# Degree counting on GpSimd split into two bf16 tables, with its semaphores, add order and fold matmuls

A Trainium2 kernel in raw Bass, reviewed for correctness before it was run.

## The reference

~~~python
import numpy as np
import jax
import jax.numpy as jnp
def _softmax(x, axis=-1):
    return jax.nn.softmax(x, axis=axis)
def _gelu(x):
    return jax.nn.gelu(x, approximate=True)
def _silu(x):
    return jax.nn.silu(x)
def _sigmoid(x):
    return jax.nn.sigmoid(x)
def _layernorm(x, axis=-1, eps=1e-05):
    m = jnp.mean(x, axis=axis, keepdims=True)
    v = jnp.var(x, axis=axis, keepdims=True)
    return (x - m) / jnp.sqrt(v + eps)
def _scatter_add(tgt, idx, src, axis=0):
    return tgt.at[idx].add(src)
def _segment_sum(src, seg, n):
    return jax.ops.segment_sum(src, seg, n)
kernel_name = 'mk_gnn_resnorm_d2_gnn_r16_531f1e'
def setup_inputs(seed: int=0):
    np.random.seed(seed)
    _w = jnp.asarray
    def _rec_inputs():
        import jax
        import jax.numpy as jnp
        _gk = jax.random.key(seed)
        x = -0.000202 + 1 * jax.random.normal(jax.random.fold_in(_gk, 1), (6250, 64), jnp.float32)
        src = jax.random.randint(jax.random.fold_in(_gk, 2), (200000,), 0, 6250, jnp.int32)
        dst = jax.random.randint(jax.random.fold_in(_gk, 3), (200000,), 0, 6250, jnp.int32)
        _o = jnp.argsort(dst, stable=True)
        src = src[_o]
        dst = dst[_o]
        edge_attr3_2x64 = jax.random.uniform(jax.random.fold_in(_gk, 12), (200000, 2, 64), jnp.float32, 0.0, 1)
        return (x, src, dst, edge_attr3_2x64)
    x, src, dst, edge_attr3_2x64 = _rec_inputs()
    def _L0_gnn_setup():
        import jax, jax.numpy as jnp
        import numpy as np
        BETA = 0.2
        GAMMA = 0.95
        N_NODES = 6250
        N_EDGES = 100000
        D = 64
        key = jax.random.key(seed)
        k1, k2, k3, k4 = jax.random.split(key, 4)
        z = jax.random.normal(k1, (N_NODES, D), dtype=jnp.float32)
        e = jax.random.uniform(k2, (N_EDGES, 2, D), dtype=jnp.float32)
        src = jax.random.randint(k3, (N_EDGES,), 0, N_NODES, dtype=jnp.int64)
        dst = jax.random.randint(k4, (N_EDGES,), 0, N_NODES, dtype=jnp.int64)
        return {'z': z, 'e': e, 'src': src, 'dst': dst}
    _L0_gnn_all = _L0_gnn_setup()
    _L0_gnn_in = {k: v for k, v in _L0_gnn_all.items() if k in ()}
    del _L0_gnn_all
    def _L1_gnn_setup():
        import jax, jax.numpy as jnp
        import numpy as np
        N_NODES = 3125
        N_EDGES = 25000
        FEAT = 64
        HEADS = 4
        key = jax.random.key(seed)
        k = jax.random.split(key, 7)
        x = jax.random.normal(k[0], (N_NODES, FEAT), dtype=jnp.float32)
        edge_index = jax.random.randint(k[1], (2, N_EDGES), 0, N_NODES, dtype=jnp.int32)
        s = 1.0 / np.sqrt(FEAT)
        Wq = jax.random.normal(k[2], (HEADS, FEAT, FEAT), dtype=jnp.float32) * s
        Wk = jax.random.normal(k[3], (HEADS, FEAT, FEAT), dtype=jnp.float32) * s
        Wv = jax.random.normal(k[4], (HEADS, FEAT, FEAT), dtype=jnp.float32) * s
        Wout = jax.random.normal(k[5], (FEAT, FEAT), dtype=jnp.float32) * s
        return {'x': x, 'Wq': Wq, 'Wk': Wk, 'Wv': Wv, 'Wout': Wout, 'edge_index': edge_index}
    _L1_gnn_all = _L1_gnn_setup()
    _L1_gnn_in = {k: v for k, v in _L1_gnn_all.items() if k in ('Wq', 'Wk', 'Wv', 'Wout')}
    del _L1_gnn_all
    return {'x': x, 'src': src, 'dst': dst, 'edge_attr3_2x64': edge_attr3_2x64, 'L1_gnn_Wq': _L1_gnn_in['Wq'], 'L1_gnn_Wk': _L1_gnn_in['Wk'], 'L1_gnn_Wv': _L1_gnn_in['Wv'], 'L1_gnn_Wout': _L1_gnn_in['Wout']}
def reference(x, src, dst, edge_attr3_2x64, L1_gnn_Wq, L1_gnn_Wk, L1_gnn_Wv, L1_gnn_Wout):
    import jax
    import jax.numpy as jnp
    def _L0_gnn_ref(z, e, src, dst):
        import jax, jax.numpy as jnp
        import numpy as np
        BETA = 0.2
        GAMMA = 0.95
        N_NODES = 6250
        N_EDGES = 100000
        D = 64
        n = z.shape[0]
        zmax = jnp.max(z, axis=-1, keepdims=True)
        e0 = e[:, 0, :]
        e1 = e[:, 1, :]
        q = GAMMA * zmax[src] * e1 + e0
        sum_q = jax.ops.segment_sum(q, dst, num_segments=n)
        sum_ac = jax.ops.segment_sum(e1, dst, num_segments=n)
        z_new = BETA * z + (1.0 - BETA) * sum_q / (sum_ac + 1e-06)
        deg = jax.ops.segment_sum(jnp.ones(dst.shape, dtype=z.dtype), dst, num_segments=n)
        return jnp.where(deg[:, None] > 0, z_new, z)
    def _L1_gnn_ref(x, Wq, Wk, Wv, Wout, edge_index):
        import jax, jax.numpy as jnp
        import numpy as np
        N_NODES = 3125
        N_EDGES = 25000
        FEAT = 64
        HEADS = 4
        sender, receiver = (edge_index[0], edge_index[1])
        n = x.shape[0]
        scale = x.shape[1] ** (-0.5)
        Q = jnp.einsum('nf,hfd->hnd', x, Wq)
        K = jnp.einsum('nf,hfd->hnd', x, Wk)
        V = jnp.einsum('nf,hfd->hnd', x, Wv)
        s = jnp.einsum('hef,hef->eh', Q[:, receiver], K[:, sender]) * scale
        m = jax.ops.segment_max(s, receiver, num_segments=n)
        p = jnp.exp(s - m[receiver])
        denom = jax.ops.segment_sum(p, receiver, num_segments=n)
        alpha = p / denom[receiver]
        msg = alpha.T[:, :, None] * V[:, sender]
        agg = jax.vmap(lambda mh: jax.ops.segment_sum(mh, receiver, num_segments=n))(msg)
        out = jnp.nan_to_num(agg.mean(axis=0))
        return x + out @ Wout
    edge_index = jnp.stack([src, dst])
    x = _layernorm(x + _L0_gnn_ref(x, edge_attr3_2x64, src, dst), axis=-1)
    x = _layernorm(x + _L1_gnn_ref(x, L1_gnn_Wq, L1_gnn_Wk, L1_gnn_Wv, L1_gnn_Wout, edge_index), axis=-1)
    return x
_drawn_inputs = setup_inputs
def setup_inputs(seed=0):
    import zlib
    import numpy as np
    out = dict(_drawn_inputs(seed))
    spreads = {}
    factors = {}
    for name, (base, spread) in spreads.items():
        noise = np.random.default_rng([zlib.crc32(name.encode()), seed]).standard_normal(out[name].shape)
        drawn = base * np.exp(spread * noise) if base else spread * noise
        out[name] = jnp.asarray(drawn.astype(out[name].dtype))
    for name, factor in factors.items():
        out[name] = (out[name] * factor).astype(out[name].dtype)
    return out
~~~

## The kernel before

This version passed the check below.

Parts that the change does not touch are left out, as marked.

~~~python
from contextlib import ExitStack
import numpy as np
import concourse.bass as bass
from concourse import mybir
ALU = mybir.AluOpType
ACT = mybir.ActivationFunctionType
F32 = mybir.dt.float32
BF16 = mybir.dt.bfloat16
I32 = mybir.dt.int32
AX_X = mybir.AxisListType.X
P = 128
CPP = 4
CH = P * CPP
BETA, GAMMA = 0.2, 0.95
MASKED = -1.0e30
NO_MAX = 1.0e25
FMAX = 3.4028234663852886e38
def gnn_resnorm_kernel(nc, x, src, dst, edge, Wq, Wk, Wv, Wout, out):
    N, D = x.shape
    E = src.shape[0]
    H = Wq.shape[0]
    NB = -(-N // P)
    NPAD = NB * P
    GN = P // H // 2
    NG = NPAD // GN
    NW = NG // 2
    WPB = P // (2 * GN)
    HP = P // 2
    D2 = 2 * D
    EW = D2 + 1
    FULL = E // CH
    SJ = 2 * CPP
    SC = P * SJ
    NS = -(-E // SC)
    TAIL = (E - (NS - 1) * SC) // CPP
    S1 = 7
    UN = 28
    HEAD = UN
    RQ = 7
    W = 24
    QT = 32
    LANES = NB
    S2 = 8
    SB = 3
# ... lines 45 to 47 left out
    NCH = FULL + 1
    NC = -(-NCH // S2) * S2
    NBL = NC // S2
    EPAD = NC * CH
    TP_ = NC // CPP
    assert NS % UN == 0 and UN % S1 == 0 and UN % HB4 == 0 and NS % 2 == 0 and HEAD > 3 and HB4 * SJ * 2 * W + CH <= S2 * CPP * D and SJ * NB + 4 * W <= CH and UN % (4 * RQ) == 0 and 0 < TAIL <= P and (E - (NS - 1) * SC) % CPP == 0 and NC % CPP == 0
    assert NS * SC == EPAD and 2 * TP_ == NS and (NCH - H2) % U2 == 0 and NBL > SB and E - FULL * CH > 0 and (E - FULL * CH) % CPP == 0 and 2 * W <= D and TP_ % 16 == 2 and NS % 4 == 0
    UG = -(-NB // 4)
    assert NB % 4 == 1
    LAST = N - (NB - 1) * P
    ctx = ExitStack()
    with ctx:
        def sb(name, shape, dt=F32):
            return ctx.enter_context(nc.sbuf_tensor(name, shape, dt))
        def pb(name):
            return ctx.enter_context(nc.psum_tensor(name, [P, 512], F32))
        def sem(name):
            return ctx.enter_context(nc.semaphore(name))
        dst_turned = nc.dram_tensor("dst_turned", [EPAD], F32, kind="Internal").ap()
        codes_dram = nc.dram_tensor("codes_dram", [3, EPAD + 4 * SC], BF16, kind="Internal").ap()
        x1_dram = nc.dram_tensor("x1_dram", [NPAD, D], F32, kind="Internal").ap()
        visits_dram = nc.dram_tensor("visits_dram", [7 * NC], I32, kind="Internal").ap()
        big = sb("big", [P, (NW + 1) * P])
        AN = NPAD + 2 * W
        ta = (NW + 1) * P - 2 * AN
        acc = big[:, ta:ta + 2 * AN].rearrange("p (q n) -> p q n", q=2)
        t0 = 0
        e_sb = [big[:, t0 + k * SC:t0 + (k + 1) * SC].rearrange("p (h c e) -> p h c e", h=2, c=CPP) for k in range(S1)]
        RE = CPP * CH
# ... lines 77 to 82 left out
        dst_low = big[0:TP_, t1 + RE:t1 + 2 * RE]
        tmp = big[:, t1:t1 + NB * D]
        U = big[0:D, :]
        assert t1 + 2 * RE <= ta and 3 * RE <= S1 * SC and NB * D <= 2 * RE
        x1 = sb("x1", [P, NB * D])
        x1v = x1[:, :].rearrange("p (b d) -> p b d", d=D)
        tmpv = tmp[:, :].rearrange("p (b d) -> p b d", d=D)
        stat = sb("stat", [P, 4 * NB])
        ident = sb("ident", [P, P])
        lohi = sb("lohi", [TP_, 4 * CPP])
        lohi_i = sb("lohi_i", [TP_, 12 * CPP], I32)
        wide = sb("wide", [TP_, 2 * CPP])
        wide_i = sb("wide_i", [TP_, 2 * CPP], I32)
        visits = sb("visits", [1, 7 * NC + 4], I32)
        words = sb("words", [TP_, 4 * CPP], I32)
        wv = sb("wv", [P, H, D])
        wo = sb("wo", [P, D])
        A = sb("A", [P, H, D])
        present_w = sb("present_w", [P, NB])
        eps = sb("eps", [P, 1])
        O = sb("O", [P, (NW + 1) * D])
        l_st = sb("l_st", [P, NW + 1])
        nm_st = sb("nm_st", [P, NW + 1])
        present = O[:, 0:AN]
        o1 = AN
        rel_all = O[:, o1:o1 + (NS + 2) * SJ].rearrange("p (s j) -> p s j", j=SJ)
        rel = rel_all[:, 0:NS, :]
        o2 = o1 + (NS + 2) * SJ
        o3 = o2 + (NS + 2) * SJ // 2
        hi_col = O[:, o2:o3].bitcast(BF16).rearrange("p (s j) -> p s j", j=SJ)
        rows = [O[:, o3 + k * CH:o3 + (k + 1) * CH].bitcast(BF16) for k in range(RQ)]
        assert o3 + RQ * CH <= (NW + 1) * D
        HB = RE // 2
        row_a, row_b, sq_a, row_q = (O[0:TP_, k * HB:(k + 1) * HB].bitcast(BF16) for k in range(4))
        dst_raw = O[0:TP_, 4 * HB:4 * HB + RE].bitcast(I32)
        assert 4 * HB + RE <= AN
        XS = sb("XS", [P, S2 * CPP * D])
        hi_i = XS[0:TP_, 0:RE].bitcast(I32)
        hz = [XS[:, k * SJ * 2 * W:(k + 1) * SJ * 2 * W].rearrange("p (j w) -> p j w", j=SJ) for k in range(HB4)]
        dst_bs = sb("dst_bs", [P, 4 * CH], I32)
        dst_b = [big[D:96, k * S2 * CH:(k + 1) * S2 * CH] for k in range(SB)]
        idx2 = [dst_bs[:, 3 * CH + k * S2 * CPP:3 * CH + (k + 1) * S2 * CPP] for k in range(SB)]
        assert SB * S2 * CH <= ta and SB * S2 * CPP <= CH
        dst_perm = big[0:TP_, t1 + RE:t1 + 2 * RE]
        XT = [sb(f"XT{k}", [96, CH]) for k in range(2)] + [dst_bs[0:96, 0:CH].bitcast(F32)]
        wq, wk, wqT, wkT = (XT[k][0:D, a:a + H * D].rearrange("f (h d) -> f h d", h=H) for k in range(2) for a in (0, H * D))
        Ubuf = [sb(f"Ubuf{k}", [96, P]) for k in range(3)]
        win_ids = sb("win_ids", [96, NG])
        row_j = sb("row_j", [96, 2])
# ... lines 132 to 134 left out
        PTX = PmX
# ... lines 136 to 141 left out
        rsumX = sb("rsumX", [P, 1])
        rmax = sb("rmax", [P, 2])
        cur = sb("cur", [P, 2])
        nm_old = sb("nm_old", [P, 2])
        alpha = sb("alpha", [P, 2])
        rsum = sb("rsum", [P, 2])
        near = [t.bitcast(BF16) for t in (dst_bs[:, 0:CH], dst_bs[:, CH:2 * CH], XS[:, S2 * CPP * D - CH:S2 * CPP * D], dst_bs[:, 3 * CH:4 * CH])]
        picked = PmPT[:, :].rearrange("p (s e) -> p s e", s=2)[:, :, 0:SJ * LANES]
        HH = SJ * LANES // 2
        hi_hot = [t.bitcast(BF16) for t in (PmX[:, 0:2 * HH], big[:, t1 + 2 * RE:t1 + 2 * RE + 2 * HH])]
        assert t1 + 2 * RE + 2 * HH <= ta
        table3 = sb("table3", [P, 3, LANES], BF16)
        code_w = sb("code_w", [P, P], BF16)
        code_t = big[:, t1 + RE:t1 + RE + P]
        code_c = sb("code_c", [P, 4])
        code_i = sb("code_i", [P, 3], I32)
        lane_ids = dst_bs[:, 2 * CH:2 * CH + HH].bitcast(BF16)
        win_rel = sb("win_rel", [P, W])
        zm = [sb(f"zm{k}", [P, 2 * SJ]) for k in range(2)]
        hzp = [XS[:, k * SJ * 4 * W:(k + 1) * SJ * 4 * W].rearrange("p (j w) -> p j w", w=2 * W) for k in range(2)]
        relX = sb("relX", [P, SJ])
        part2 = dst_bs[:, 2 * CH + HH:2 * CH + HH + 8 * W].bitcast(F32)
        part1 = dst_bs[:, 2 * CH + HH + 8 * W:2 * CH + HH + 12 * W].bitcast(F32)
        assert HH + 12 * W <= CH
        ones = sb("ones", [P, 1])
        TB = 4
        GW = 4 * D
        TG = -(-NB // TB)
        TW = TB * D
        sum_e = [XS[:, k * GW:(k + 1) * GW] for k in range(2)]
        ratio = [XS[:, (2 + k) * GW:(3 + k) * GW] for k in range(3)]
        sum_q = [XS[:, (5 + k) * GW:(6 + k) * GW] for k in range(3)]
        sq1 = [Pm[:, k * GW:(k + 1) * GW] for k in range(2)]
        xt1 = [PT[:, k * GW:(k + 1) * GW] for k in range(2)]
        OT = [XS[:, k * 2 * CH:(k + 1) * 2 * CH] for k in range(2)]
        agg = [Pm[:, k * TW:(k + 1) * TW] for k in range(2)]
        aggT = [PT[:, k * TW:(k + 1) * TW] for k in range(2)]
        eqm = PmX[:, 0:TW].bitcast(mybir.dt.uint32)
        sqr = [big[:, k * TW:(k + 1) * TW] for k in range(2)]
        psA, psS, psS1, psT = (pb(n) for n in ("psA", "psS", "psS1", "psT"))
        psVX = ctx.enter_context(nc.psum_tensor("psVX", [P, 1024], F32))
        psV, psX = psVX[:, 0:512], psVX[:, 512:1024]
        psM, psN = (pb(n) for n in ("psM", "psN"))
        zpair = psVX[:, :].rearrange("p (s e) -> p s e", s=2)[:, :, 0:SJ * LANES]
        psSc = (psS, psS1)
        psVc = (psV, psM)
        psXc = (psX, psN)
        psO = ((psA, psS), (psS1, psT))
        psQ = (psV, psX)
# ... lines 191 to 194 left out
        turn_banks = (psA, psS1, psV, psM)
        fold_a, fold_b = (psA, psS1), (psS, psT)
        u_turn, u_banks = (psX, psN), ((psV, psM), (psS1, psT))
        s_dstt, s_dsts, s_x, s_w, s_dall, s_sall, s_vst, s_vld, s_codes, s_coded = (
# ... lines 199 to 206 left out
        lr1 = [sem(f"rows_loaded{k}") for k in range(RQ)]
        (b_done, oh_done, z_done, hi_done, sel_done, zm_done, hot_done, hz_done, seg_done, add_done, deg_read, deg_done,
         deg_t, summed, half_added) = (
            sem(n) for n in ("distances_done", "near_done", "lanes_done", "hi_hot_done", "picked_done", "zm_done", "hot_done",
                             "hz_done", "seg_done", "add_done", "deg_read", "deg_done", "deg_part", "deg_summed", "half_added"))
        s_max, s_pass, s_passd, s_passp, s_moved = (sem(n) for n in ("passes_known", "pass_over", "pass_summed", "pass_counted", "span_moved"))
        s_all1, s_fold, s_zero = (sem(n) for n in ("sums_complete", "folded", "state_zeroed"))
        g_e, g_q, g_ratio, g_prod, g_diff, g_mid, g_sq, g_var, g_dev, g_inv = (
# ... lines 215 to 261 left out
        def _(sp):
            LR = E - (TP_ - 1) * RE
            TM = TP_ // 16 * 16
# ... lines 265 to 294 left out
            sp.wait_ge(s_vst, 65)
            sp.dma_start(visits[0:1, 0:7 * NC], visits_dram.rearrange("(a n) -> a n", a=1)).then_inc(s_vld, 32)
            def load_rows(g, slot):
                for q in range(4):
                    sp.dma_start(rows[slot][q * QT:q * QT + 3, :].rearrange("r (u e) -> r u e", u=2),
                                 codes_dram[:, bass.ds(g * 4 * SC, 4 * SC)].rearrange("r (u q e) -> r u q e", u=2, q=4)[:, :, q, :]).then_inc(lr1[slot], 16)
            def load_edges(t, slot):
                if isinstance(t, int) and t == NS - 1:
                    sp.dma_start(e_sb[slot][0:TAIL, 0, :, :], tail_v).then_inc(ld1[slot], 16)
                else:
                    sp.dma_start(e_sb[slot][:, :, :, :], edge_v[bass.ds(t, 1)].rearrange("s p h c d -> (s p) h c d")).then_inc(ld1[slot], 16)
            over, segs, pairs = (sp.alloc_register(n) for n in ("pass_over", "seg_base", "pair_base"))
            sp.reg_mov(over, 1)
            sp.reg_mov(segs, 0)
            sp.reg_mov(pairs, 0)
            def load_step(t, k, i):
                seg0, pair0 = sp.snap(segs, min_val=0), sp.snap(pairs, min_val=0)
                if not (isinstance(t, int) and t < S1):
                    sp.wait_ge(seg_done, seg0 + (t - S1 + 4))
                load_edges(t, k % S1)
                g = (k + 11) // 4
# ... lines 316 to 321 left out
            sp.wait_ge(s_max, 1)
            with sp.Fori(0, sp.value_load(visits[0:1, 7 * NC:7 * NC + 1], min_val=1, max_val=300)):
                now = sp.snap(over, min_val=1)
                sp.reg_add(over, over, 1)
                sp.wait_ge(s_pass, now)
                for g in range(3):
                    load_rows(g, g % RQ)
                for t in range(HEAD):
                    load_step(t, t, None)
                if NS > 2 * UN:
                    with nc.Fori(0, (NS - 2 * UN) // UN, engines=(sp.engine,), hint_back_edge=True) as i:
                        for k in range(UN):
                            load_step(i * UN + (HEAD + k), HEAD + k, i)
# ... lines 335 to 368 left out
        def _(pool):
# ... lines 370 to 374 left out
            pool.iota(lane_ids, [[0, SJ], [1, LANES]], base=0, channel_multiplier=0,
                      allow_small_or_imprecise_dtypes=True)
            pool.iota(win_rel[:, :], [[1, W]], base=0, channel_multiplier=0,
                      allow_small_or_imprecise_dtypes=True)
            pool.iota(code_i[:, 0:1], [[0, 1]], base=0, channel_multiplier=1).then_inc(s_const, 1)
            pool.wait_ge(s_const, 3)
            pool.iota(win_ids[D:96, :], [[GN, NG]], base=0, channel_multiplier=0,
                      allow_small_or_imprecise_dtypes=True).then_inc(s_const, 1)
            pool.wait_ge(s_const, 4)
            pool.iota(row_j[D:96, :], [[0, 2]], base=0, channel_multiplier=1,
                      allow_small_or_imprecise_dtypes=True).then_inc(s_const, 1)
            pool.wait_ge(s_const, 5)
            for t in Ubuf:
# ... lines 388 to 391 left out
                mask_w = t[D:96, :].rearrange("j (g h n) -> j g h n", g=2, h=H)
                last = pool.affine_select(out=mask_w, in_=mask_w, compare_op=ALU.is_equal, fill=0.0, base=0,
                                          pattern=[[-GN, 2], [0, H], [-1, GN]], channel_multiplier=1)
            last.then_inc(s_const, 1)
            pool.wait_ge(s_const, 7)
            pool.memset(acc, 0.0).then_inc(s_acc0, 1)
            pool.memset(ones[:, :], 1.0)
            pool.wait_ge(s_coded, 144)
            pool.wait_ge(s_rel, 1)
            pool.memset(present, 0.0).then_inc(s_pres0, 1)
            lo_p = [pool.alloc_register(f"low{q}") for q in range(4)]
            pcc = pool.alloc_register("superchunk")
            ppc = pool.alloc_register("pair")
            pool.reg_mov(ppc, 1)
            over = pool.alloc_register("pass_over")
            pool.reg_mov(pcc, 1)
            pool.reg_mov(over, 1)
            def present_pair(t, k):
                buf = hzp[k // 2 % 2]
                hot4 = buf.rearrange("p (h j) w -> p h j w", h=4)
                h2 = part2.rearrange("p (h j w) -> p h j w", h=4, j=2)
                h1 = part1.rearrange("p (h w) -> p h w", h=4)
                vv, pp = pool.snap(pcc, min_val=1), pool.snap(ppc, min_val=1)
                nxt = pool.snap(vv + 1, min_val=1)
                pool.load(lo_p, visits[0:1, bass.ds(t * 2, 4)])
                spans = [present[:, bass.ds(pool.snap(r, min_val=0, max_val=AN - W), W)] for r in lo_p]
                pool.wait_ge(hot_done, pp)
                pool.wait_ge(zm_done, pp)
                pool.tensor_tensor(buf[:, :, W:2 * W], buf[:, :, 0:W], zm[k // 2 % 2][:, :].unsqueeze(2).broadcast_to([P, 2 * SJ, W]), ALU.mult).then_inc(hz_done, 1)
                pool.tensor_tensor(h2, hot4[:, :, 0:2, 0:W], hot4[:, :, 2:4, 0:W], ALU.add).then_inc(deg_read, 1)
                pool.wait_ge(deg_read, pp + 1)
                pool.wait_ge(deg_done, vv)
                pool.tensor_tensor(h1, h2[:, :, 0, :], h2[:, :, 1, :], ALU.add).then_inc(summed, 1)
                pool.wait_ge(summed, pp)
                pool.tensor_tensor(spans[0], spans[0], h1[:, 0, :], ALU.add).then_inc(deg_t, 1)
                pool.wait_ge(deg_t, vv)
                pool.tensor_tensor(spans[1], spans[1], h1[:, 1, :], ALU.add).then_inc(deg_done, 1)
                pool.wait_ge(deg_done, nxt)
                pool.tensor_tensor(spans[2], spans[2], h1[:, 2, :], ALU.add).then_inc(deg_t, 1)
                pool.wait_ge(deg_t, nxt)
                pool.tensor_tensor(spans[3], spans[3], h1[:, 3, :], ALU.add).then_inc(deg_done, 1)
                pool.reg_add(pcc, pcc, 2)
                pool.reg_add(ppc, ppc, 1)
            pool.wait_ge(s_init, 2)
            pool.wait_ge(s_max, 1)
            with pool.Fori(0, pool.value_load(visits[0:1, 7 * NC:7 * NC + 1], min_val=1, max_val=300)):
                now = pool.snap(over, min_val=1)
                pool.wait_ge(s_pass, now)
                pool.reg_add(over, over, 1)
                for t in range(0, HEAD, 2):
                    present_pair(t, t)
                if NS > HEAD:
                    with nc.Fori(0, (NS - HEAD) // UN, engines=(pool.engine,), hint_back_edge=True) as i:
                        for k in range(0, UN, 2):
                            present_pair(i * UN + (HEAD + k), HEAD + k)
                counted = pool.snap(pcc, min_val=1)
                pool.wait_ge(deg_done, counted)
                pool.sem_inc(s_passp, 1)
            pool.sem_inc(s_all1, 1)
            pool.wait_ge(s_all1, 2)
            pool.memset(O[:, NPAD:(NW + 1) * D], 0.0)
            def towards(g):
                b0, nb = wide_of(g)
                n = nb * D
                r, x_ = ratio[g % 3][:, 0:n], x1[:, b0 * D:b0 * D + n]
                pool.wait_ge(g_q, g + 1)
                last = pool.memset(O[:, b0 * P:(b0 + nb) * P], 0.0)
                if g == UG - 1:
                    last.then_inc(s_zero, 1)
                pool.tensor_tensor(r, r, sum_q[g % 3][:, 0:n], ALU.mult).then_inc(g_prod, 1)
                pool.wait_ge(g_prod, g + 1)
                pool.tensor_tensor(r, r, x_, ALU.subtract).then_inc(g_diff, 1)
                pool.wait_ge(g_diff, g + 1)
                r3 = r.rearrange("p (b d) -> p b d", d=D)
                pool.tensor_tensor(r3, r3, present_w[:, b0:b0 + nb].unsqueeze(2).broadcast_to([P, nb, D]), ALU.mult).then_inc(g_ratio, 1)
            def normalise(g):
                b0, nb = wide_of(g)
                x_ = x1v[:, b0:b0 + nb, :]
                pool.wait_ge(g_inv, g + 1)
                pool.tensor_tensor(x_, x_, stat[:, 3 * NB + b0:3 * NB + b0 + nb].unsqueeze(2).broadcast_to([P, nb, D]), ALU.mult).then_inc(s_x1, 1)
            for g in range(UG + 4):
# ... lines 473 to 477 left out
            for c in range(NCH):
# ... lines 479 to 483 left out
                for j in range(CPP):
                    if j == CPP // 2 and c >= S2:
                        pool.wait_ge(s_done, c - S2 + 6)
                    pool.indirect_dma_start(xs(k, j), None, x1_dram,
                                            bass.IndirectOffsetOnAxis(ap=idx2[b % SB][:, k * CPP + j:k * CPP + j + 1], axis=0)).then_inc(xg[k], 16)
            for g in range(TG):
                if g == 0:
                    pool.wait_ge(s_on, 1)
                if g > 1:
                    pool.wait_ge(s_y, g - 1)
                pool.memset(aggT[g % 2], 0.0).then_inc(s_zero_agg, 1)
        @block.vector
        def _(dve):
            links = [0]
            def link(ins):
                links[0] += 1
                ins.then_inc(dch, 1)
                dve.wait_ge(dch, links[0])
            dve.memset(src_raw[(TP_ - 1) // 32 * 32:TP_, :], 0)
            dve.memset(dst_raw[(TP_ - 1) // 32 * 32:TP_, :], -1)
            dve.memset(code_c[:, 0:1], 1.0)
            link(dve.memset(x1v[:, NB - 1, :], 0.0))
            dve.sem_inc(s_init, 1)
            dve.sem_inc(s_x, 16)
            for s, n in ((z_done, 4), (sel_done, 1), (hz_done, 1), (half_added, 3), (add_done, 4), (seg_done, 3), (deg_read, 1), (deg_done, 1), (s_pass, 1)):
                dve.sem_inc(s, n)
            for ps in psG:
                dve.memset(ps[:, :], 0.0)
            dve.sem_inc(s_init, 1)
            def split(t, h=2):
                return t.rearrange("r (h p j) -> r h j p", h=2 * h, j=CPP)
            def lanes_first(t, h=2):
                return t.rearrange("r (h j p) -> r h j p", h=2 * h, j=CPP)
            dve.wait_ge(s_sall, 48)
            link(dve.tensor_scalar(lo_a, src_raw, 4, 7, ALU.logical_shift_right, ALU.bitwise_and))
            link(dve.tensor_scalar(lo_b, src_raw, 15, None, ALU.bitwise_and))
            link(dve.tensor_scalar(lanes_first(row_a), split(lo_a), -4.0, None, ALU.add))
            dve.sem_inc(s_codes, 1)
            link(dve.tensor_scalar(hi_i, src_raw, 7, None, ALU.logical_shift_right))
            dve.sem_inc(s_hii, 1)
            link(dve.tensor_scalar(lanes_first(row_b), split(lo_b), -8.0, None, ALU.add))
            dve.sem_inc(s_codes, 1)
            link(dve.tensor_tensor(sq_a, row_a, row_a, ALU.mult))
            link(dve.tensor_tensor(row_q, row_b, row_b, ALU.mult))
            link(dve.tensor_tensor(row_q, row_q, sq_a, ALU.add))
            dve.sem_inc(s_codes, 1)
            dve.wait_ge(s_dall, 48)
            link(dve.tensor_copy(dst_all, dst_raw))
            link(dve.tensor_scalar(dst_low, dst_all, 0.0, float(NPAD), ALU.is_lt, ALU.mult))
# ... lines 533 to 557 left out
            link(dve.tensor_tensor(col(7), col(3), col(6), ALU.subtract))
            for f, k in enumerate((7, 6, 3, 11)):
                last = dve.tensor_copy(words[:, :].rearrange("p (k f) -> p k f", f=4)[:, :, f], col(k))
            link(last)
# ... lines 562 to 601 left out
            def add_sums(lo, ps, h):
                o = acc[:, :, bass.ds(lo, W)]
                return dve.tensor_tensor(o, o, ps[:, h * 2 * W:(h + 1) * 2 * W].rearrange("p (q w) -> p q w", q=2), ALU.add)
            def hots(t, q):
                r = rel_all[:, bass.ds(t, 2), :].rearrange("p s j -> p (s j)")
                dve.tensor_tensor(hzp[q][:, :, 0:W], win_rel[:, :].unsqueeze(1).broadcast_to([P, 2 * SJ, W]),
                                  r.unsqueeze(2).broadcast_to([P, 2 * SJ, W]), ALU.is_equal).then_inc(hot_done, 1)
            def hi_hots(t, q):
                hi = hi_col[:, bass.ds(t, 2), :].rearrange("p s j -> p (s j)")
                dve.tensor_tensor(hi_hot[q].rearrange("p (j w) -> p j w", w=LANES), lane_ids[:, 0:LANES].unsqueeze(1).broadcast_to([P, 2 * SJ, LANES]),
                                  hi.unsqueeze(2).broadcast_to([P, 2 * SJ, LANES]), ALU.is_equal).then_inc(hi_done, 1)
            def low(q, n):
                return dve.snap(lo_d[q][n], min_val=0, max_val=AN - W)
            def sums_pair(t, k):
                first = isinstance(t, int) and t < 2
# ... lines 617 to 620 left out
                if not first:
                    dve.load(lo_d[q], visits[0:1, bass.ds(t * 2 - 4, 4)])
                dve.wait_ge(z_done, vv + 5)
                dve.wait_ge(hi_done, pp)
                dve.tensor_tensor(picked, zpair, hi_hot[q].rearrange("p (s e) -> p s e", s=2), ALU.mult).then_inc(sel_done, 1)
                if not second:
                    dve.wait_ge(half_added, vv)
                    add_sums(low(1 - q, 3), psG[1], 1).then_inc(add_done, 1)
                dve.wait_ge(sel_done, pp + 1)
                dve.tensor_reduce(zm[q][:, :].rearrange("p (s j) -> p s j", s=2), picked.rearrange("p s (j w) -> p s j w", w=LANES), AX_X, ALU.add).then_inc(zm_done, 1)
                if not first:
                    dve.wait_ge(seg_done, v1)
                    dve.wait_ge(add_done, v1)
                    add_sums(low(q, 0), psG[0], 0).then_inc(half_added, 1)
                hi_hots(t + 2, 1 - q)
                if not first:
                    dve.wait_ge(half_added, v1)
                    add_sums(low(q, 1), psG[0], 1).then_inc(add_done, 1)
                dve.wait_ge(seg_done, v2)
                dve.wait_ge(deg_read, pp)
                hots(t + 2, 1 - q)
                if not first:
                    dve.wait_ge(add_done, v2)
                    add_sums(low(q, 2), psG[1], 0).then_inc(half_added, 1)
                dve.reg_add(tc, tc, 2)
                dve.reg_add(pc, pc, 1)
            def last_sums():
                v = [dve.snap(tc, min_val=1)]
                v += [dve.snap(v[0] + n, min_val=1) for n in (1, 2, 3)]
                dve.load(lo_d[0], visits[0:1, 2 * NS - 4:2 * NS])
                dve.wait_ge(half_added, v[0])
                add_sums(low(1, 3), psG[1], 1).then_inc(add_done, 1)
                for n in range(2):
                    dve.wait_ge(seg_done, v[n + 1])
                    dve.wait_ge(add_done, v[n + 1])
                    add_sums(low(0, 2 * n), psG[n], 0).then_inc(half_added, 1)
                    dve.wait_ge(half_added, v[n + 1])
                    add_sums(low(0, 2 * n + 1), psG[n], 1).then_inc(add_done, 1)
                dve.wait_ge(add_done, v[3])
            dve.wait_ge(s_vld, 32)
            fewest = visits[0:1, 7 * NC:7 * NC + 1]
# ... lines 662 to 695 left out
            def take_sums(g):
# ... lines 697 to 700 left out
                dve.tensor_tensor(sum_q[g % 3][:, 0:n].rearrange("p (b d) -> p b d", d=D),
                                  fold_a[g % 2][:, 0:nb * P].rearrange("p (b e) -> p b e", e=P)[:, :, 0:D],
                                  sum_q[g % 3][:, 0:n].rearrange("p (b d) -> p b d", d=D), ALU.add)
                dve.tensor_scalar(present_w[:, b0:b0 + nb], fold_b[g % 2][:, GW:GW + nb], 0.5, 1.0 - BETA, ALU.is_gt, ALU.mult).then_inc(g_q, 1)
            def centre_first(g):
                b0, nb = wide_of(g)
# ... lines 707 to 739 left out
            HALVES = (slice(0, HP), slice(HP, P))
# ... lines 741 to 898 left out
        def _(act):
# ... lines 900 to 921 left out
            def near_step(k):
                vv = act.snap(ac, min_val=1)
                if k % 2 == 0:
                    pair = act.snap(bc, min_val=1)
                    act.wait_ge(b_done, pair)
                    act.reg_add(bc, bc, 1)
                act.wait_ge(z_done, vv)
                for h in range(2):
                    last = act.activation(near[k % 4][:, h * CH:(h + 1) * CH], psD[k % 2][h][:, :], ACT.Relu,
# ... lines 931 to 990 left out
            def take_U(t, cols, s):
                even, odd = cols
                act.copy(t[0:D, 0:HP], U[:, bass.ds(even * P, HP)])
                act.copy(t[0:D, HP:P], U[:, bass.ds(odd * P + HP, HP)]).then_inc(s, 1)
            def take_rows(t, b):
                tv = t[0:D, :].rearrange("f (j i p) -> f i j p", j=CPP // 2, i=2)
# ... lines 997 to 1077 left out
        def _(pe):
# ... lines 1079 to 1085 left out
            for h in range(H):
                last = pe.matmul(psX[0:D, h * D:(h + 1) * D], wqT[:, h, :], wkT[:, h, :], start=True, stop=True)
            last.then_inc(s_A, 1)
            def turn_columns(rows_, done):
                v = rows_.rearrange("r (h p j) -> r h j p", h=4, j=CPP)
                for b, ps in enumerate(turn_banks):
                    for j in range(4):
                        last = pe.transpose(ps[:, j * TP_:(j + 1) * TP_], v[:, b, j, :], ident[0:TP_, 0:TP_])
# ... lines 1094 to 1113 left out
            def distances(slot, part):
                for q in range(4):
                    r = slice(q * QT, q * QT + 3)
                    last = pe.matmul(psD[q // 2][q % 2][:, :], code_w[r, :], rows[slot][r, part * CH:(part + 1) * CH], start=True, stop=True)
                last.then_inc(b_done, 1)
            def lanes(k):
                for j in range(SJ):
                    for c in range(3):
                        last = pe.matmul(psZ[k % 2][:, j * LANES:(j + 1) * LANES], near[k % 4][:, j * P:(j + 1) * P], table3[:, c, :],
                                         start=(c == 0), stop=(c == 2))
                last.then_inc(z_done, 1)
            def sums_of(slot, buf, ps, done):
                for j in range(SJ):
# ... lines 1127 to 1132 left out
            def sums_step(k, vv, pp):
                loaded = pe.snap(edges_r, min_val=16)
                pe.wait_ge(hz_done, pp)
                pe.wait_ge(add_done, vv)
                pe.wait_ge(ld1[k % S1], loaded)
                sums_of(k % S1, hz[k % HB4], psG[k % 2], seg_done)
                if k % S1 == S1 - 1:
                    pe.reg_add(edges_r, edges_r, 16)
# ... lines 1141 to 1149 left out
            def pair(t, k):
# ... lines 1151 to 1155 left out
                distances(u // 2 % RQ, u % 2)
                pe.wait_ge(sel_done, pp)
                lanes(k)
                lanes(k + 1)
# ... lines 1160 to 1164 left out
            pe.wait_ge(s_relc, 4)
            pe.wait_ge(s_Ac, 1)
            pe.wait_ge(s_init, 2)
            pe.wait_ge(s_tab, 1)
            pe.wait_ge(s_max, 1)
            with pe.Fori(0, pe.value_load(visits[0:1, 7 * NC:7 * NC + 1], min_val=1, max_val=300)):
                rows_of(0)
                distances(0, 0)
                for t in range(0, HEAD, 2):
                    pair(t, t)
                if NS > HEAD:
                    with nc.Fori(0, (NS - HEAD) // UN, engines=(pe.engine,), hint_back_edge=True) as i:
                        for k in range(0, UN, 2):
                            pair(i * UN + (HEAD + k), HEAD + k)
                sums_pair(NS - 2, pe.snap(pc, min_val=1), pe.snap(ppc, min_val=1))
            pe.wait_ge(s_all1, 2)
            for g in range(UG):
                b0, nb = wide_of(g)
                if g > 1:
                    pe.wait_ge(g_q, g - 1)
                for b in range(nb):
                    n0 = (b0 + b) * P
                    pe.transpose(fold_a[g % 2][:, b * P:(b + 1) * P], acc[:, 0, n0:n0 + P], ident[:, :])
                    pe.matmul(fold_b[g % 2][:, b * D:(b + 1) * D], acc[:, 1, n0:n0 + P], ident[:, D:D2], start=True, stop=True)
                    last = pe.matmul(fold_b[g % 2][:, GW + b:GW + b + 1], present[:, n0:n0 + P], ones[:, :], start=True, stop=True)
                last.then_inc(s_fold, 1)
            def turn_nodes(u):
                b0, nb = wide_of(u)
                pe.wait_ge(s_x1, u + 1)
                if u > 1:
                    pe.wait_ge(s_xTc, u - 1)
                for j in range(-(-nb // 2)):
                    w = min(2, nb - 2 * j) * D
                    last = pe.transpose(u_turn[u % 2][0:w, j * P:(j + 1) * P], x1[:, (b0 + 2 * j) * D:(b0 + 2 * j) * D + w], ident[:, :])
                last.then_inc(s_xT, 1)
            def through_A(u):
                nb = wide_of(u)[1]
                pe.wait_ge(s_xTc, u + 1)
                if u == 1:
                    pe.wait_ge(g_q, UG)
                if u > 1:
                    pe.wait_ge(s_uc, u - 1)
                    pe.wait_ge(s_ud, u - 1)
                for hp in range(2):
                    for i in range(min(2, nb)):
                        n = -(-nb // 2) * P
                        r = slice(i * D, (i + 1) * D)
                        last = pe.matmul(u_banks[u % 2][i][:, hp * 2 * P:hp * 2 * P + n], A[r, 2 * hp:2 * hp + 2, :].rearrange("f h d -> f (h d)"),
                                         xt1[u % 2][r, 0:n], start=True, stop=True)
                last.then_inc(s_up, 1)
            pe.wait_ge(s_Ac, 1)
# ... lines 1216 to 1223 left out
            xv = pe.alloc_register("further_visit")
            visits_r = [pe.alloc_register(f"visits{q}") for q in range(8)]
            pe.reg_mov(cc, H2 + 1)
            pe.reg_mov(xv, 1)
# ... lines 1228 to 1240 left out
            def further_visits(J):
                with pe.If_ne(visits_r[J % 8], 1):
                    with pe.Fori(1, pe.snap(visits_r[J % 8], min_val=2, max_val=NW)):
                        xx = pe.snap(xv, min_val=1)
                        pe.wait_ge(x_mask, xx)
                        pe.wait_ge(x_u, xx)
                        pe.matmul(psA[:, :], Ubuf[2][:, :], XT[J % 3][:, :], start=True, stop=True).then_inc(x_s, 1)
                        pe.wait_ge(x_exp, xx)
                        pe.sem_inc(turn_steps, 1)
# ... lines 1250 to 1253 left out
            def attend(m, J, i):
# ... lines 1255 to 1258 left out
                if on(0) and J % 4 == 0:
                    pe.load(visits_r[J % 8:J % 8 + 4], visits[0:1, bass.ds(m + 5 * NC, 4)])
                if on(0):
                    pe.wait_ge(xg[J % S2], 16 * CPP * (J // S2 + 1) + (0 if i is None else i * (16 * CPP * U2 // S2)))
# ... lines 1263 to 1271 left out
                if on(1):
                    pe.wait_ge(mask_done, vv)
                    pe.wait_ge(u_done, vv)
                    pe.matmul(psSc[1 - a][:, :], Ubuf[1 - a][:, :], XT[(J - 1) % 3][:, :], start=True, stop=True).then_inc(s_done, 1)
                if not isinstance(m, int):
                    pe.reg_add(cc, cc, 1)
            for m in range(H2):
                attend(m, m, None)
            with nc.Fori(0, (NCH - H2) // U2, engines=(pe.engine,), hint_back_edge=True) as i:
                for k in range(U2):
                    attend(i * U2 + (H2 + k), H2 + k, i)
# ... lines 1283 to 1306 left out
            def through_out(g):
# ... lines 1308 to 1310 left out
                for b in range(blocks(g)):
                    for r in (slice(0, D), slice(D, P)):
                        last = pe.matmul(psY[g % 2][r, b * D:(b + 1) * D], aggT[g % 2][r, b * D:(b + 1) * D], wo[r, :], start=True, stop=True)
                last.then_inc(s_y, 1)
            turn_O(0)
# ... lines 1316 to 1322 left out
_INS = ["x", "src", "dst", "edge_attr3_2x64", "L1_gnn_Wq", "L1_gnn_Wk", "L1_gnn_Wv", "L1_gnn_Wout"]
def kernel(**inputs):
# ... lines 1325 to 1328 left out
    for name in _INS:
        a = np.ascontiguousarray(inputs[name])
        arrays[f"in_{name}"] = a
        args.append(nc.dram_tensor(f"in_{name}", a.shape, mybir.dt.from_np(a.dtype), kind="ExternalInput").ap())
    out = nc.dram_tensor("out", inputs["x"].shape, F32, kind="ExternalOutput").ap()
# ... lines 1334 to 1337 left out
~~~

## The change

The per-partition edge counts in `present` formed one serial chain of four dependent adds per pair on GpSimd. The change views the same bytes as two bf16 tables, `present_h[0]` and `present_h[1]`, so that even and odd spans form two independent chains tracked by `deg_t` and `deg_done`. The `h1` sum moves ahead of the chain waits to hide latency. The fold on TensorE then sums both tables with two accumulating bf16 matmuls against a bf16 `ones`.

~~~diff
--- before.py
+++ after.py
@@ -103,8 +103,9 @@
         O = sb("O", [P, (NW + 1) * D])
         l_st = sb("l_st", [P, NW + 1])
         nm_st = sb("nm_st", [P, NW + 1])
         present = O[:, 0:AN]
+        present_h = [present.bitcast(BF16)[:, h * AN:(h + 1) * AN] for h in range(2)]
         o1 = AN
         rel_all = O[:, o1:o1 + (NS + 2) * SJ].rearrange("p (s j) -> p s j", j=SJ)
         rel = rel_all[:, 0:NS, :]
         o2 = o1 + (NS + 2) * SJ
@@ -162,9 +163,9 @@
         relX = sb("relX", [P, SJ])
         part2 = dst_bs[:, 2 * CH + HH:2 * CH + HH + 8 * W].bitcast(F32)
         part1 = dst_bs[:, 2 * CH + HH + 8 * W:2 * CH + HH + 12 * W].bitcast(F32)
         assert HH + 12 * W <= CH
-        ones = sb("ones", [P, 1])
+        ones = sb("ones", [P, 1], BF16)
         TB = 4
         GW = 4 * D
         TG = -(-NB // TB)
         TW = TB * D
@@ -412,24 +413,24 @@
                 h2 = part2.rearrange("p (h j w) -> p h j w", h=4, j=2)
                 h1 = part1.rearrange("p (h w) -> p h w", h=4)
                 vv, pp = pool.snap(pcc, min_val=1), pool.snap(ppc, min_val=1)
                 nxt = pool.snap(vv + 1, min_val=1)
-                pool.load(lo_p, visits[0:1, bass.ds(t * 2, 4)])
-                spans = [present[:, bass.ds(pool.snap(r, min_val=0, max_val=AN - W), W)] for r in lo_p]
                 pool.wait_ge(hot_done, pp)
                 pool.wait_ge(zm_done, pp)
                 pool.tensor_tensor(buf[:, :, W:2 * W], buf[:, :, 0:W], zm[k // 2 % 2][:, :].unsqueeze(2).broadcast_to([P, 2 * SJ, W]), ALU.mult).then_inc(hz_done, 1)
                 pool.tensor_tensor(h2, hot4[:, :, 0:2, 0:W], hot4[:, :, 2:4, 0:W], ALU.add).then_inc(deg_read, 1)
+                pool.load(lo_p, visits[0:1, bass.ds(t * 2, 4)])
+                spans = [present_h[n % 2][:, bass.ds(pool.snap(r, min_val=0, max_val=AN - W), W)] for n, r in enumerate(lo_p)]
                 pool.wait_ge(deg_read, pp + 1)
+                pool.tensor_tensor(h1, h2[:, :, 0, :], h2[:, :, 1, :], ALU.add).then_inc(summed, 1)
+                pool.wait_ge(deg_t, vv)
                 pool.wait_ge(deg_done, vv)
-                pool.tensor_tensor(h1, h2[:, :, 0, :], h2[:, :, 1, :], ALU.add).then_inc(summed, 1)
                 pool.wait_ge(summed, pp)
                 pool.tensor_tensor(spans[0], spans[0], h1[:, 0, :], ALU.add).then_inc(deg_t, 1)
-                pool.wait_ge(deg_t, vv)
                 pool.tensor_tensor(spans[1], spans[1], h1[:, 1, :], ALU.add).then_inc(deg_done, 1)
+                pool.wait_ge(deg_t, nxt)
+                pool.tensor_tensor(spans[2], spans[2], h1[:, 2, :], ALU.add).then_inc(deg_t, 1)
                 pool.wait_ge(deg_done, nxt)
-                pool.tensor_tensor(spans[2], spans[2], h1[:, 2, :], ALU.add).then_inc(deg_t, 1)
-                pool.wait_ge(deg_t, nxt)
                 pool.tensor_tensor(spans[3], spans[3], h1[:, 3, :], ALU.add).then_inc(deg_done, 1)
                 pool.reg_add(pcc, pcc, 2)
                 pool.reg_add(ppc, ppc, 1)
             pool.wait_ge(s_init, 2)
@@ -444,8 +445,9 @@
                     with nc.Fori(0, (NS - HEAD) // UN, engines=(pool.engine,), hint_back_edge=True) as i:
                         for k in range(0, UN, 2):
                             present_pair(i * UN + (HEAD + k), HEAD + k)
                 counted = pool.snap(pcc, min_val=1)
+                pool.wait_ge(deg_t, counted)
                 pool.wait_ge(deg_done, counted)
                 pool.sem_inc(s_passp, 1)
             pool.sem_inc(s_all1, 1)
             pool.wait_ge(s_all1, 2)
@@ -504,9 +506,9 @@
             dve.memset(code_c[:, 0:1], 1.0)
             link(dve.memset(x1v[:, NB - 1, :], 0.0))
             dve.sem_inc(s_init, 1)
             dve.sem_inc(s_x, 16)
-            for s, n in ((z_done, 4), (sel_done, 1), (hz_done, 1), (half_added, 3), (add_done, 4), (seg_done, 3), (deg_read, 1), (deg_done, 1), (s_pass, 1)):
+            for s, n in ((z_done, 4), (sel_done, 1), (hz_done, 1), (half_added, 3), (add_done, 4), (seg_done, 3), (deg_read, 1), (deg_t, 1), (deg_done, 1), (s_pass, 1)):
                 dve.sem_inc(s, n)
             for ps in psG:
                 dve.memset(ps[:, :], 0.0)
             dve.sem_inc(s_init, 1)
@@ -1185,9 +1187,10 @@
                 for b in range(nb):
                     n0 = (b0 + b) * P
                     pe.transpose(fold_a[g % 2][:, b * P:(b + 1) * P], acc[:, 0, n0:n0 + P], ident[:, :])
                     pe.matmul(fold_b[g % 2][:, b * D:(b + 1) * D], acc[:, 1, n0:n0 + P], ident[:, D:D2], start=True, stop=True)
-                    last = pe.matmul(fold_b[g % 2][:, GW + b:GW + b + 1], present[:, n0:n0 + P], ones[:, :], start=True, stop=True)
+                    for h in range(2):
+                        last = pe.matmul(fold_b[g % 2][:, GW + b:GW + b + 1], present_h[h][:, n0:n0 + P], ones[:, :], start=(h == 0), stop=(h == 1))
                 last.then_inc(s_fold, 1)
             def turn_nodes(u):
                 b0, nb = wide_of(u)
                 pe.wait_ge(s_x1, u + 1)
~~~

## The check

The check is the build for the chip, then a run in the instruction-level simulator with its race detector on. The run must end, and the outputs must be finite and agree with the reference within bounds. The ways it can end:

A. it passes
B. a data race: two accesses to the same memory (SBUF, PSUM or DRAM) that nothing orders, a PSUM bank conflict among them
C. a semaphore race: a wait that different increments can meet, or an increment or clear that is not ordered with a wait and can change what the wait sees
D. deadlock or hang: instructions wait on each other for ever, whether the build finds the cycle, the simulator stops, or the run times out
E. NaN or inf turns up in an output or on the way
F. wrong values: finite, but they differ from the reference by more than the check allows
G. a read of memory that was never written or still holds another tile's data, or an access out of bounds
H. the build refuses the kernel: no space, an operand or instruction that the hardware rules do not allow, or a check of the builder such as low-precision accumulation
I. the chip stops the program with an error

## The review, before the run

Sizes used below: N = 6250, NB = 49, NPAD = 6272, W = 24, AN = 6320, UG = 13. `wide_of` is not shown; UG and the bank widths imply groups of four blocks, 512 nodes each.

**Chain semaphores.** `deg_t` and `deg_done` both start at 1, and `pcc` starts at 1 and grows by 2.
- In the first pair `wait_ge(deg_t, 1)` is met by the initial increment. `spans[0]` raises it to 2, `wait_ge(deg_t, nxt)` asks for 2, and `spans[2]` raises it to 3, which is the next `vv`.
- `deg_done` does the same through `spans[1]` and `spans[3]`.
- The pass ends by waiting for `counted` on both.
- GpSimd increments only after `s_init` reaches 2, so the vector engine's initial increment cannot mix with its own. Safe.

**`h1` written before the chain waits.** `part1` is a single buffer, and `spans[2]` and `spans[3]` of the previous pair may still be reading it. The write follows `pool.wait_ge(deg_read, pp + 1)`, which this pair's `h2` add raises. That add follows the old spans in the same queue. The passing version already relies on a later increment covering earlier work of one engine, as in `link(last)` after the four `words` copies. `h2` is protected by `summed`. Safe.

**Register load.** `lo_p` is loaded before `spans` is built, and the earlier spans have already been issued. Safe.

**Dtypes and numerics.**
- The counts are small integers, exact in bf16, and are only compared with 0.5.
- The existing `row_q` add already writes bf16 through `tensor_tensor`, and `picked` already mixes fp32 and bf16 inputs on the vector engine.
- Both matmul operands are now bf16. The zero fill through `present` is zero in either dtype.

**PSUM.** The `h == 0` matmul starts the column and the `h == 1` matmul follows with no other write to that bank between them. The accumulation is sound under the Trainium skill's PSUM page: a start clears the bank's written bits, and the next matmul adds where the bit is set.

**Bytes of `present` against the clearing of `O`.** This is the place that deserves the least trust. `present` is `O[:, 0:AN]`, and GpSimd clears `O` during the fold with `last = pool.memset(O[:, b0 * P:(b0 + nb) * P], 0.0)` after `pool.wait_ge(g_q, g + 1)`. With fp32 counts, node n was word n, so group g cleared exactly the words that fold g had finished reading. Now node n of half 0 is at word n/2, and node n of half 1 is at word 3160 + n/2. The memset ranges did not change.

- Group 0 clears words 0 to 511, which hold half 0 of nodes 0 to 1023. Fold 1 reads nodes 512 to 1023, which are words 256 to 511.
- TensorE makes no wait for fold 1, because `if g > 1` guards it. The memset waits only for `g_q` >= 1, which follows fold 0. Nothing orders fold 1's read with that write.
- Group 1 clears words 512 to 1023 after `g_q` >= 2. Fold 2 reads words 512 to 767 after `g_q` >= 1, and fold 3 reads words 768 to 1023 after `g_q` >= 2. Both are unordered with the memset.
- In later groups the clearing runs well ahead of the fold. Fold 5 needs words 1280 to 1535, which group 2 clears after `g_q` >= 3, while fold 5 itself waits for `g_q` >= 4. Those half-0 counts are lost, and nodes whose edges fell only in even chunks would be taken as having degree zero.
- The tail overlaps as well. Half 1 of block 48 occupies words 6232 to 6295, but `pool.memset(O[:, NPAD:(NW + 1) * D], 0.0)` clears from word 6272. Nodes 6224 to 6249 lose their half-1 counts.

The layout is therefore wrong in value too, but the detector sees an unordered TensorE read and GpSimd write of the same bytes of `O` as early as fold 1. No line shown adds a wait between them.

Chances: A 3%, B 80%, C 2%, D 1%, E 1%, F 10%, G 1%, H 2%, I 0%.

Forecast: B

## The result

The version failed with a data race.

~~~text
RaceCondition: Single-core race (core 0)
WRITE(O) without proper synchronization with prior op READ(O) which is PE instruction #8300, but this WRITE is only synchronized with PE instructions through #8297.
Prior Instruction I-29347 :  PE Matmult out=[dt.float32@psT_set+256:[[512, 128], [1, 1]]] in=[dt.bfloat16@ones_set:[[1, 128], [1, 1]], dt.bfloat16@O_set+512:[[25216, 128], [1, 128]]] start_tensor_calc=True stop_tensor_calc=False tile_size=(128, 128) tile_position=(0, 0) 
Current Instruction I-3139 :  PL Memset wait:S[group_q_kept]>=1 out=[dt.float32@O_set:[[12608, 128], [1, 512]]] mode=Const constant=0 
  Fil
~~~

## The repair

A later version passed the same check. Against the failing version:

~~~diff
--- before.py
+++ after.py
@@ -445,25 +445,27 @@
                     with nc.Fori(0, (NS - HEAD) // UN, engines=(pool.engine,), hint_back_edge=True) as i:
                         for k in range(0, UN, 2):
                             present_pair(i * UN + (HEAD + k), HEAD + k)
                 counted = pool.snap(pcc, min_val=1)
                 pool.wait_ge(deg_t, counted)
                 pool.wait_ge(deg_done, counted)
                 pool.sem_inc(s_passp, 1)
             pool.sem_inc(s_all1, 1)
             pool.wait_ge(s_all1, 2)
-            pool.memset(O[:, NPAD:(NW + 1) * D], 0.0)
+            pool.memset(O[:, NPAD // 2:AN // 2], 0.0)
+            pool.memset(O[:, AN // 2 + NPAD // 2:(NW + 1) * D], 0.0)
             def towards(g):
                 b0, nb = wide_of(g)
                 n = nb * D
                 r, x_ = ratio[g % 3][:, 0:n], x1[:, b0 * D:b0 * D + n]
                 pool.wait_ge(g_q, g + 1)
-                last = pool.memset(O[:, b0 * P:(b0 + nb) * P], 0.0)
+                for o in (0, AN // 2):
+                    last = pool.memset(O[:, o + b0 * HP:o + (b0 + nb) * HP], 0.0)
                 if g == UG - 1:
                     last.then_inc(s_zero, 1)
                 pool.tensor_tensor(r, r, sum_q[g % 3][:, 0:n], ALU.mult).then_inc(g_prod, 1)
                 pool.wait_ge(g_prod, g + 1)
                 pool.tensor_tensor(r, r, x_, ALU.subtract).then_inc(g_diff, 1)
                 pool.wait_ge(g_diff, g + 1)
                 r3 = r.rearrange("p (b d) -> p b d", d=D)
                 pool.tensor_tensor(r3, r3, present_w[:, b0:b0 + nb].unsqueeze(2).broadcast_to([P, nb, D]), ALU.mult).then_inc(g_ratio, 1)
             def normalise(g):
~~~

## Which parts matter

Each of these was run through the same check:

- only the part of the repair at lines 454 to 454 (from `pool.memset(O[:, NPAD:(NW + 1) * D], 0.0)`) of the failing version: failed with a data race, as before
- only the part of the repair at lines 460 to 460 (from `last = pool.memset(O[:, b0 * P:(b0 + nb) * P], 0.0)`) of the failing version: passed the check

## Why

**The layout.** `present` is `O[:, 0:AN]` with AN = 6320 fp32 words. The change reads the same bytes as two bf16 tables through `present_h = [present.bitcast(BF16)[:, h * AN:(h + 1) * AN] for h in range(2)]`. Node n used to be word n. Now half 0 of node n lies in word n/2, and half 1 in word 3160 + n/2.

Two later clears of those words were not moved; the one in the race is `last = pool.memset(O[:, b0 * P:(b0 + nb) * P], 0.0)`. In fp32, group g cleared exactly the words that fold g had read, so `pool.wait_ge(g_q, g + 1)` was enough. In bf16, group 0's words 0 to 511 hold half 0 of nodes 0 to 1023, which are the nodes of folds 0 and 1.

**The message.** The write is a GpSimd memset of 512 fp32 words at the start of `O`, waiting for `group_q_kept` >= 1. That is `towards(0)`.

The read is a matmul of bf16 `ones` and `O_set+512`, into `psT_set+256`, with start True and stop False. `fold_b[1]` is psT, GW is 256, and n0 = 512 is block 4. So it is fold 1, first block, h = 0. It reads bf16 elements 512 to 639, which are words 256 to 319, inside the cleared range.

TensorE does not wait for `g_q` before fold 1 (`if g > 1:`). The memset waits only for a count that follows fold 0. The tool puts the ordered TensorE work at #8297 and the read at #8300. That fits the transpose and the `acc` matmul as the two between, if each takes one number.

**The repair.** Replacing line 460 removes the race, and the run of that part alone passed. For each `o in (0, AN // 2)` it clears words `o + b0 * HP` to `o + (b0 + nb) * HP`. Those are the half-0 and half-1 words of group g's own nodes, which fold g has read before `g_q` reaches g + 1. This is a cure, because write and read again cover the same nodes under the existing wait.

Replacing line 454 alone failed with the race as before, since the `towards` memset was unchanged. It is still a sensible correction. `O[:, NPAD:(NW + 1) * D]` starts at word 6272, while half 1 of nodes 6224 to 6271 lies in words 6272 to 6295 and is still to be read by the last fold. The new second line starts at 6296. The new first line clears half 0's padding, words 3136 to 3159.

**Not settled.** The run with only line 460 repaired kept the old tail clear and passed. Counts are only compared with 0.5, so a node with an even-span count survives; other nodes may differ within the bounds. No run tells which. The failing run stopped at the race, so the values it would have given are not shown.

The split semaphores, the `deg_t` start value, the earlier `h1` add and the two accumulating matmuls are unchanged by the repair, and with them in place the run that replaced only line 460 passed.

## On a chip

Yes, it could do harm: TensorE and GpSimd run independently and only semaphores order them, as the Trainium skill's architecture overview states. Fold 1 could therefore read zeros in place of half-0 counts and take some nodes for edgeless. No chip run is shown, so whether the clear would win there is not known.

## The review in hindsight

The review was right in letter, line and place. The deciding step was to recompute node addresses for the new element size and set them against the unchanged memset: "Group 0 clears words 0 to 511, which hold half 0 of nodes 0 to 1023. Fold 1 reads nodes 512 to 1023, which are words 256 to 511." The tool reported that very pair.

One step went too far. It called fold 5's half-0 counts "lost" because group 2 clears after `g_q` >= 3 and fold 5 waits for `g_q` >= 4. Those two waits alone do not put the memset before the read, so the lines shown support only a race there.

The tail arithmetic, words 6232 to 6295 against a clear from 6272, is correct. The run that repaired only line 460 shows it was not enough to fail the check.

## What to carry to other kernels

When a buffer is viewed again with a narrower element or split into halves, recompute the byte range of every other user of those bytes, including clears in code the change does not touch. A wait that was enough when group g's clear covered exactly what group g had read stops being enough once the clear covers group g + 1's data. A passing check does not prove every clear correct: here a tail clear that overlaps live counts passed once the race was gone.
